# Second expert rows in the final combine: accumulating DMA replaced by a separate load and a VectorE add

A Trainium2 kernel in raw Bass, reviewed for correctness before it was run.

## The reference

~~~python
import numpy as np
import jax
import jax.numpy as jnp
def _softmax(x, axis=-1):
    return jax.nn.softmax(x, axis=axis)
def _gelu(x):
    return jax.nn.gelu(x, approximate=True)
def _silu(x):
    return jax.nn.silu(x)
def _sigmoid(x):
    return jax.nn.sigmoid(x)
def _layernorm(x, axis=-1, eps=1e-05):
    m = jnp.mean(x, axis=axis, keepdims=True)
    v = jnp.var(x, axis=axis, keepdims=True)
    return (x - m) / jnp.sqrt(v + eps)
def _scatter_add(tgt, idx, src, axis=0):
    return tgt.at[idx].add(src)
def _segment_sum(src, seg, n):
    return jax.ops.segment_sum(src, seg, n)
kernel_name = 'mk_adaln_d1_jaxref_r4_5d569c'
def setup_inputs(seed: int=0):
    np.random.seed(seed)
    _w = jnp.asarray
    def _L0_attn_setup():
        import jax, jax.numpy as jnp
        import numpy as np
        HEAD_DIM = 128
        HIDDEN_DIM = 256
        B, S = (4, 1024)
        key = jax.random.key(seed)
        k_x, k_q, k_k, k_v, k_o = jax.random.split(key, 5)
        scale = 1.0 / np.sqrt(HIDDEN_DIM)
        return {'x': jax.random.normal(k_x, (B, S, HIDDEN_DIM), dtype=jnp.float32), 'head_dim_mask': jnp.ones((HEAD_DIM,), dtype=jnp.int32), 'w_q': jax.random.normal(k_q, (HIDDEN_DIM, HEAD_DIM), dtype=jnp.float32) * scale, 'w_k': jax.random.normal(k_k, (HIDDEN_DIM, HEAD_DIM), dtype=jnp.float32) * scale, 'w_v': jax.random.normal(k_v, (HIDDEN_DIM, HEAD_DIM), dtype=jnp.float32) * scale, 'w_o': jax.random.normal(k_o, (HEAD_DIM, HIDDEN_DIM), dtype=jnp.float32) * (1.0 / np.sqrt(HEAD_DIM))}
    _L0_attn_in = _L0_attn_setup()
    def _L0_ffn_setup():
        import jax, jax.numpy as jnp
        import numpy as np
        B, S, H = (2, 512, 256)
        E_ROUTED = 8
        TOP_K = 2
        I = 512
        key = jax.random.key(seed)
        ks = jax.random.split(key, 9)
        s = 0.02
        return {'x': jax.random.normal(ks[0], (B, S, H), dtype=jnp.float32), 'shared_gate': jax.random.normal(ks[1], (I, H), dtype=jnp.float32) * s, 'shared_up': jax.random.normal(ks[2], (I, H), dtype=jnp.float32) * s, 'shared_down': jax.random.normal(ks[3], (H, I), dtype=jnp.float32) * s, 'gate_w': jax.random.normal(ks[4], (E_ROUTED, H, I), dtype=jnp.float32) * s, 'up_w': jax.random.normal(ks[5], (E_ROUTED, H, I), dtype=jnp.float32) * s, 'down_w': jax.random.normal(ks[6], (E_ROUTED, I, H), dtype=jnp.float32) * s, 'router_w': jax.random.normal(ks[7], (E_ROUTED, H), dtype=jnp.float32) * s, 'routing_bias': jnp.zeros((E_ROUTED,), dtype=jnp.float32)}
    _L0_ffn_in = _L0_ffn_setup()
    _L0_c = _w((lambda *s: np.random.randn(*s).astype(np.float32) * 0.05)(4, 256))
    _L0_wmod = _w((lambda *s: np.random.randn(*s).astype(np.float32) * 0.05)(256, 6 * 256) * 256 ** (-0.5))
    _d = {'L0_attn_x': _L0_attn_in['x'], 'L0_attn_head_dim_mask': _L0_attn_in['head_dim_mask'], 'L0_attn_w_q': _L0_attn_in['w_q'], 'L0_attn_w_k': _L0_attn_in['w_k'], 'L0_attn_w_v': _L0_attn_in['w_v'], 'L0_attn_w_o': _L0_attn_in['w_o'], 'L0_ffn_shared_gate': _L0_ffn_in['shared_gate'], 'L0_ffn_shared_up': _L0_ffn_in['shared_up'], 'L0_ffn_shared_down': _L0_ffn_in['shared_down'], 'L0_ffn_gate_w': _L0_ffn_in['gate_w'], 'L0_ffn_up_w': _L0_ffn_in['up_w'], 'L0_ffn_down_w': _L0_ffn_in['down_w'], 'L0_ffn_router_w': _L0_ffn_in['router_w'], 'L0_ffn_routing_bias': _L0_ffn_in['routing_bias'], 'L0_c': _L0_c, 'L0_wmod': _L0_wmod}
    _x0 = _d['L0_attn_x']
    _d['L0_attn_x'] = jax.random.normal(jax.random.fold_in(jax.random.key(seed), 1), (4, 2048, 256), dtype=_x0.dtype)
    del _x0
    return _d
def reference(L0_attn_x, L0_attn_head_dim_mask, L0_attn_w_q, L0_attn_w_k, L0_attn_w_v, L0_attn_w_o, L0_ffn_shared_gate, L0_ffn_shared_up, L0_ffn_shared_down, L0_ffn_gate_w, L0_ffn_up_w, L0_ffn_down_w, L0_ffn_router_w, L0_ffn_routing_bias, L0_c, L0_wmod):
    def _L0_attn_ref(x, head_dim_mask, w_q, w_k, w_v, w_o):
        import jax, jax.numpy as jnp
        import numpy as np
        HEAD_DIM = 128
        HIDDEN_DIM = 256
        B, S = (4, 1024)
        q = jnp.einsum('bsh,hd->bsd', x, w_q)
        k = jnp.einsum('bsh,hd->bsd', x, w_k)
        v = jnp.einsum('bsh,hd->bsd', x, w_v)
        scale = 1.0 / jnp.sqrt(jnp.asarray(HEAD_DIM, dtype=x.dtype))
        scores = jnp.einsum('bqd,bkd->bqk', q, k) * scale
        A = jax.nn.softmax(scores, axis=-1)
        h = jnp.einsum('bqk,bkd->bqd', A, v)
        h = h * head_dim_mask.astype(h.dtype)
        y = jnp.einsum('bsd,dh->bsh', h, w_o)
        return y
    def _L0_ffn_ref(x, shared_gate, shared_up, shared_down, gate_w, up_w, down_w, router_w, routing_bias):
        import jax, jax.numpy as jnp
        import numpy as np
        B, S, H = (2, 512, 256)
        E_ROUTED = 8
        TOP_K = 2
        I = 512
        b, s, h = x.shape
        shared = jnp.einsum('bsi,hi->bsh', jax.nn.silu(jnp.einsum('bsh,ih->bsi', x, shared_gate)) * jnp.einsum('bsh,ih->bsi', x, shared_up), shared_down)
        logits = jnp.einsum('bsh,eh->bse', x, router_w) + routing_bias
        probs = jax.nn.sigmoid(logits)
        scores, indices = jax.lax.top_k(probs, TOP_K)
        scores = scores / jnp.sum(scores, axis=-1, keepdims=True)
        t = b * s
        xf = x.reshape(t, h)
        idx = indices.reshape(t, TOP_K)
        sc = scores.reshape(t, TOP_K)
        w = jnp.zeros((t, E_ROUTED), dtype=x.dtype)
        w = w.at[jnp.arange(t)[:, None], idx].add(sc)
        g = jax.nn.silu(jnp.einsum('th,ehi->tei', xf, gate_w))
        u = jnp.einsum('th,ehi->tei', xf, up_w)
        combined = jnp.einsum('tei,eih,te->th', g * u, down_w, w)
        return shared + combined.reshape(b, s, h)
    x = L0_attn_x
    mod = (_silu(L0_c) @ L0_wmod).reshape(L0_c.shape[0], 6, 1, -1)
    sa, ca, ga, sb, cb, gb = (mod[:, 0], mod[:, 1], mod[:, 2], mod[:, 3], mod[:, 4], mod[:, 5])
    ga = (2 * (ga >= 0) - 1) * jnp.maximum(jnp.abs(ga), 0.25)
    gb = (2 * (gb >= 0) - 1) * jnp.maximum(jnp.abs(gb), 0.25)
    h = _layernorm(x, axis=-1) * (1 + ca) + sa
    x = x + ga * _L0_attn_ref(h, L0_attn_head_dim_mask, L0_attn_w_q, L0_attn_w_k, L0_attn_w_v, L0_attn_w_o)
    h = _layernorm(x, axis=-1) * (1 + cb) + sb
    x = x + gb * _L0_ffn_ref(h, L0_ffn_shared_gate, L0_ffn_shared_up, L0_ffn_shared_down, L0_ffn_gate_w, L0_ffn_up_w, L0_ffn_down_w, L0_ffn_router_w, L0_ffn_routing_bias)
    return x
_drawn_inputs = setup_inputs
def setup_inputs(seed=0):
    import zlib
    import numpy as np
    out = dict(_drawn_inputs(seed))
    spreads = {'L0_ffn_routing_bias': (0.0, 0.8)}
    factors = {'L0_attn_w_q': 3.309,
     'L0_attn_w_k': 3.311,
     'L0_attn_w_v': 3.154,
     'L0_attn_w_o': 3.13,
     'L0_ffn_shared_gate': 8.0,
     'L0_ffn_shared_up': 8.0,
     'L0_ffn_shared_down': 8.0,
     'L0_ffn_gate_w': 8.0,
     'L0_ffn_up_w': 8.0,
     'L0_ffn_down_w': 8.0,
     'L0_ffn_router_w': 8.0,
     'L0_c': 2.892,
     'L0_wmod': 2.89}
    for name, (base, spread) in spreads.items():
        noise = np.random.default_rng([zlib.crc32(name.encode()), seed]).standard_normal(out[name].shape)
        drawn = base * np.exp(spread * noise) if base else spread * noise
        out[name] = jnp.asarray(drawn.astype(out[name].dtype))
    for name, factor in factors.items():
        out[name] = (out[name] * factor).astype(out[name].dtype)
    return out
~~~

## The kernel before

This version passed the check below.

Parts that the change does not touch are left out, as marked.

~~~python
from contextlib import ExitStack
from itertools import chain
import numpy as np
import concourse.bass as bass
from concourse import mybir
F32 = mybir.dt.float32
F32R = mybir.dt.float32r
BF16 = mybir.dt.bfloat16
I32 = mybir.dt.int32
U32 = mybir.dt.uint32
ALU = mybir.AluOpType
ACT = mybir.ActivationFunctionType
AX_X = mybir.AxisListType.X
P = 128
EPS = 1e-5
FLOOR = 0.25
ds = bass.ds
def product(pe, out, l_hi, l_lo, r_hi, r_lo, first=True, last=True):
    pe.matmul(out, l_hi, r_hi, start=first, stop=False)
    pe.matmul(out, l_hi, r_lo, start=False, stop=False)
    return pe.matmul(out, l_lo, r_hi, start=False, stop=last)
def hold(eng, d, semaphore, value):
    eng.wait_ge(semaphore, value)
    eng.sem_inc(d.passed, 1)
def attention_phase(nc, d, x, cT_in, wmod, wqkv, wo, mask, router_w, router_bias):
    NB, S, H = x.shape
    D = P
    HC = H // P
    NT = S // P
    GQ = 256
    NG = S // GQ
    ALL = NB * NG
    SCALE = float(D) ** -0.5
    PAIR = 1024
    HALF = NT // 2
    RING = 3 * HALF
    QS = NG + 1
    with ExitStack() as ctx:
        sb = lambda n, s, t: ctx.enter_context(nc.sbuf_tensor(n, s, t))
        sem = lambda n: ctx.enter_context(nc.semaphore(n))
        s_pair = [ctx.enter_context(nc.psum_tensor(f"s_pair{i}", [P, PAIR], F32)) for i in range(2)]
        t_pair = ctx.enter_context(nc.psum_tensor("t_pair", [P, PAIR], F32))
        o_bank = ctx.enter_context(nc.psum_tensor("o_bank", [P, 512], F32))
        y_bank = ctx.enter_context(nc.psum_tensor("y_bank", [P, 512], F32))
        rows, ident = d.mod_rows, d.ident
        W = d.piece
        region = lambda n, s, t, o: nc.alloc_sbuf_tensor_at(n, s, t, offset=o)
        at = lambda k: d.z_at + 4 * S * k
        kT_hi, kT_lo = ([region(f"{n}{a}", [P, S], F32R, at(4 * a + k)) for a in range(2)]
                        for k, n in enumerate(("kT_hi", "kT_lo")))
        v_hi, v_lo = ([region(f"{n}{a}", [P, NT, D], F32R, at(4 * a + k + 2)) for a in range(2)]
                      for k, n in enumerate(("v_hi", "v_lo")))
        at = lambda k: d.w_shared_at + 4 * k
        XS = region("XS", [P, 3, 2, H], F32, at(0))
# ... lines 55 to 73 left out
        XR = sb("XR", [P, 3, 2, H], F32)
# ... lines 75 to 94 left out
        pT_lo = sb("pT_lo", [P, RING, GQ], F32R)
        early_hi = pT_hi[:, 0:NT, :].rearrange("p (m c) q -> p m c q", c=HC)
        early_lo = pT_lo[:, 0:NT, :].rearrange("p (m c) q -> p m c q", c=HC)
        assert nc.sbuf_base <= d.xT_at
        qT_hi = sb("qT_hi", [P, QS, GQ], F32R)
        qT_lo = sb("qT_lo", [P, QS, GQ], F32R)
        assert nc.sbuf_base >= d.xT_at + 48 * H
        PIECES = len(d.matrices)
# ... lines 103 to 122 left out
        x_v = x.rearrange("b (p t) h -> b p t h", p=P)
        x1_v = d.x1.rearrange("(b p t) h -> b p t h", p=P, t=NT)
        block = ctx.enter_context(nc.Block())
        has_m = lambda m: m < ALL
# ... lines 127 to 148 left out
        def ring(G, k):
            return (NT * G + k) % RING
        def two_tiles(ap):
            return ap.rearrange("p (t d) -> p t d", d=D)
# ... lines 153 to 414 left out
        def _(pe):
# ... lines 416 to 517 left out
            def values(G, h):
# ... lines 519 to 526 left out
                for k in range(HALF * h, HALF * h + HALF):
                    mm = product(pe, o_bank[:, 0:GQ], v_hi[b % 2][:, k, :], v_lo[b % 2][:, k, :],
                                 pT_hi[:, ring(G, k), :], pT_lo[:, ring(G, k), :], k == 0, k == NT - 1)
                if h == 1:
                    mm.then_inc(o_mm, 1)
# ... lines 532 to 761 left out
def inside(n, count):
    return not isinstance(n, int) or 0 <= n < count
def gated_blocks(ctx, nc, d, tag, count, H, I):
    HC, IC = H // P, I // P
    HALF_IC = IC // 2
    f = Namespace()
    sb = lambda n, s, t: ctx.enter_context(nc.sbuf_tensor(f"{tag}_{n}", s, t))
    sem = lambda n: ctx.enter_context(nc.semaphore(f"{tag}_{n}"))
    f.bank = [ctx.enter_context(nc.psum_tensor(f"{tag}_bank{i}", [P, 512], F32)) for i in range(8)]
# ... lines 771 to 793 left out
    def pe_turn_rows(pe, m, columns, rows, ready, value, free=None, taken=0):
        pe.wait_ge(ready, value)
        if free is not None:
            pe.wait_ge(free, taken)
        elif inside(m - 1, count):
# ... lines 799 to 879 left out
def both_halves(d, m, k):
    H = d.row - 4
# ... lines 882 to 897 left out
def turn_rows_of(pe, d, bank, m):
    HC = (d.row - 4) // P
# ... lines 900 to 912 left out
def join_statistics(dve, d, b):
    tb = slice(d.TB * b, d.TB * b + d.TB)
    mean = lambda k: d.stats1[:, tb, 3 * k + 1]
    second = lambda k: d.stats1[:, tb, 3 * k + 2]
    gap, both, squares = d.mean_gap[:, tb], d.mean_sum[:, tb], d.squares[:, tb]
    dve.tensor_tensor(gap, mean(0), mean(1), ALU.subtract).then_inc(d.moments, 1)
    dve.tensor_tensor(both, mean(0), mean(1), ALU.add).then_inc(d.moments, 1)
    dve.tensor_tensor(squares, second(0), second(1), ALU.add).then_inc(d.moments, 1)
    dve.wait_ge(d.moments, 5 * b + 3)
    dve.scalar_tensor_tensor(out=gap, in0=gap, scalar=(d.row - 4) / 4.0, in1=gap,
                             op0=ALU.mult, op1=ALU.mult).then_inc(d.moments, 1)
    dve.wait_ge(d.moments, 5 * b + 4)
    dve.tensor_tensor(squares, squares, gap, ALU.add).then_inc(d.moments, 1)
def deviations(pool, d, b):
    tb = slice(d.TB * b, d.TB * b + d.TB)
    pool.wait_ge(d.moments, 5 * b + 5)
    pool.tensor_scalar(d.mean_gap[:, tb], d.squares[:, tb], 1.0 / (d.row - 4), EPS, ALU.mult, ALU.add
                       ).then_inc(d.rstd_done, 1)
    pool.wait_ge(d.rstd_done, 2 * b + 1)
    pool.tensor_tensor(d.rstd[:, tb], d.mean_gap[:, tb], d.minus_half[:], ALU.pow).then_inc(d.rstd_done, 1)
def offsets(dve, d, first, last):
    tb = slice(d.TB * first, d.TB * last + d.TB)
    dve.wait_ge(d.rstd_done, 2 * last + 2)
    dve.scalar_tensor_tensor(out=d.offset[:, tb], in0=d.mean_sum[:, tb], scalar=-0.5, in1=d.rstd[:, tb],
                             op0=ALU.mult, op1=ALU.mult).then_inc(d.offset_done, 1)
def keep_busy(pe, d, out, n):
    for _ in range(n):
        pe.matmul(out[:, 0:4 * P].rearrange("p (k n) -> p k n", k=4), d.before[:],
                  d.ones[:].unsqueeze(1).to_broadcast([P, 4, P]), start=True, stop=True)
def columns_of(parts, lo_at, o, n):
    return lambda c: parts[:, o + n * c:o + n * c + n], lambda c: parts[:, lo_at + o + n * c:lo_at + o + n * c + n]
def ffn_phase(nc, d, out):
    E, I, W, ROW = d.E, d.I, d.piece, d.row
    H = ROW - 4
    HC, IC = H // P, I // P
    NB, NT, TB = d.NB, d.NT, d.TB
    T = P * NT
    STEPS = d.steps
    ALL = STEPS + d.extra
    B = d.blocks
    NP = d.pairs
    L0 = ALL + 2 * NP
    LATE = NT - ALL
    GROUPS = len(d.groups)
    GS = STEPS // GROUPS
    RING = d.ring
    C = 2
    CHUNKS = NT // C
    SLOTS = 8
    FIRST = 4
    chunk_order, chunks_of = [], []
    resting = iter(range((ALL + FIRST) // C))
    for i in range(LATE):
        chunks_of.append([])
        goal = len(chunk_order) + (0 if i < 4 else 1 if i % 2 and i > 9 else 2)
        if i >= FIRST + 4 and i % 2 == 0:
            chunks_of[i].append((ALL + i - 4) // C)
        while len(chunk_order) + len(chunks_of[i]) < goal:
            chunks_of[i].append(next(resting))
        first = len(chunk_order)
        chunk_order += chunks_of[i]
        chunks_of[i] = list(range(first, len(chunk_order)))
    assert len(chunk_order) == CHUNKS - 2
    chunk_order += [CHUNKS - 1, CHUNKS - 2]
    assert sorted(chunk_order) == list(range(CHUNKS))
    PIECE = I
    PIECES = 4 * W // PIECE
    Z, rows = d.Z, d.mod_rows
    with ExitStack() as ctx:
        sb = lambda n, s, t: ctx.enter_context(nc.sbuf_tensor(n, s, t))
        sem = lambda n: ctx.enter_context(nc.semaphore(n))
        f = gated_blocks(ctx, nc, d, "f", L0 + LATE, H, I)
        w_hi_done, w_lo_done = sem("w_hi_done"), sem("w_lo_done")
        x_bank, l_bank, r_bank = f.bank[3], f.bank[6], f.bank[7]
        rw_both, bias = d.rw_both, d.bias_col
        rw_hi = rw_both[:, :, 0:E]
        spare = d.spare
        SLOT = 2 * GS * ROW
        in_slot = lambda ap: ap.rearrange("p (s t h) -> p s t h", s=2, t=GS)
        of_two = lambda ap: ap.rearrange("p (a n) -> p a n", a=2)
        more, more_at = d.more, d.more_at
        h_rows = d.h_rows = [d.h_rows[0]] + [in_slot(part[:, o:o + SLOT])
                                             for part, o in ((spare, 4 * W), (more, 0), (more, SLOT))]
        early_norm, early_vt, early_gys = (of_two(spare[:, SLOT + 2 * H * k:SLOT + 2 * H * k + 2 * H]) for k in range(3))
        assert SLOT + 6 * H <= 4 * W
        gys = [early_gys, of_two(more[:, 0:2 * H])]
        f.fourth = [nc.alloc_sbuf_tensor_at(n, [P, I], F32R, offset=more_at + 4 * (2 * H + I * k))
                    for k, n in enumerate(("aT_hi3", "aT_lo3"))]
        o = 2 * H + 2 * I
        late_norm = of_two(more[:, o:o + 2 * H])
        assert o + 2 * H <= SLOT
        h = more[:, SLOT:SLOT + 4 * ROW].rearrange("p (s t h) -> p s t h", s=2, t=2)
        o = SLOT + 4 * ROW
        y, late_vt = (of_two(more[:, o + 2 * H * k:o + 2 * H * k + 2 * H]) for k in range(2))
        assert o + 4 * H <= 2 * SLOT
        rstd, offset = d.rstd, d.offset
        ride = sb("ride", [P, 2, 2, 4], F32)
        is_first = sb("is_first", [P, 2, 2], F32)
        score = sb("score", [P, 2, 2], F32)
        goes_to = sb("goes_to", [P, 2, 2], I32)
        slots = d.w_all[:, 0, 0:SLOTS * C * H].bitcast(F32).rearrange("p (r t h) -> p r t h", r=SLOTS, t=C)
        three = lambda n, t=F32: sb(n, [P, GS, 2, E], t)
        logits, probs = three("logits"), three("probs")
        logits_T = sb("logits_T", [2 * E, 4 * P], F32)
        same, coded, pick1, rest, pick2 = (three(n) for n in ("same", "coded", "pick1", "rest", "pick2"))
        chosen_bf = three("chosen_bf", BF16)
        slot = rest
        best1, code1, best2, code2, total, gap, place2 = (
            sb(n, [P, GS, 2], F32) for n in ("best1", "code1", "best2", "code2", "total", "gap", "place2"))
        base = sb("base", [P, GROUPS + 1, E], F32)
        place_i = sb("place_i", [P, 2, NT], I32)
        count = sb("count", [P, E], F32)
        nblocks = sb("nblocks", [P, E], F32)
        ends = sb("ends", [P, E], F32)
        starts = sb("starts", [P, E + 1], F32)
        moved = sb("moved", [P, E + 1], F32)
        jump = sb("jump", [P, E], F32)
        PLAN_GROUP = GROUPS - 4
        behind = h_rows[PLAN_GROUP % RING].rearrange("p s t h -> p (s t h)")[:, 0:B * E].rearrange(
            "p (m e) -> p m e", e=E)
        over = behind[:, 0:d.most, :].rearrange("p m e -> p (m e)").rearrange("p (e m) -> p e m", e=E)
        moved_by = sb("moved_by", [P, B], F32)
        PACKS = NP // 2 + 1
        expert_of = sb("expert_of", [1, B + 1], F32)
        packed = sb("packed", [1, PACKS], F32)
        free_i = sb("free_i", [1, E], I32)
        x_loaded, gate_loaded = d.x_loaded, sem("s_gate_loaded")
        router_split, offset_done = d.router_split, d.offset_done
        norm_done, scaled_done, rows_ready = d.norm_done, d.scaled_done, d.rows_ready
        single_done, vt_done = sem("single_done"), sem("f_vt_done")
        gy_done = sem("gy_done")
        logit_mm, logit_copied, logit_turned = sem("logit_mm"), sem("logit_copied"), sem("logit_turned")
        logit_done, prob_done = sem("logit_done"), sem("prob_done")
        route, rank_mm, placed = sem("route"), sem("rank_mm"), sem("placed")
        sent = [sem(f"sent{i}") for i in range(RING)]
        free_known, padded, plan = sem("free_known"), sem("padded"), sem("plan")
        h_in = [sem("h_in0"), sem("h_in1")]
        y_sent = [sem("y_sent0"), sem("y_sent1")]
        y_copied, ride_done, told = sem("y_copied"), sem("ride_done"), sem("told")
        y_in = [sem(f"y_in{i}") for i in range(SLOTS)]
        y_sum = [sem(f"y_sum{i}") for i in range(SLOTS)]
        gated_done, out_done, stored = sem("gated"), sem("out_done"), sem("stored")
        block = ctx.enter_context(nc.Block())
        CHOSEN = 12
        SCORED = CHOSEN + 6
        ROUTE = SCORED + 6
        PLAN = 20 + E - 1
        ONCE = 16 * 2 * 2 * GS
        LOG_E = E.bit_length() - 1
        shared_weights = [columns_of(d.w_shared, 3 * W, W * k, n) for k, n in enumerate((I, I, H))]
        y_v = d.y_rows[0:2 * T, :].rearrange("(k p t) h -> k p t h", k=2, p=P)
        half = lambda j, par: j // 2 if isinstance(j, int) else (j - par) // 2
        SPLIT_AT = STEPS + 6
        def at(j):
            return slice(j, j + 1) if isinstance(j, int) else ds(j, 1)
        def pairs(eng, step):
            for j in range(4):
                step(j, j % 2)
            with eng.Fori(2, NP // 2 - 1) as i:
                step(2 * i, 0)
                step(2 * i + 1, 1)
            for j in range(NP // 2 * 2 - 2, NP):
                step(j, j % 2)
        def experts(eng, j):
            at_pack = at(j // 2 if isinstance(j, int) else half(j, 0))
            packed = eng.value_load(d.table[0:1, 1, at_pack], min_val=0, max_val=E ** 4 - 1)
            return [(packed >> (LOG_E * k)) & (E - 1) for k in range(4)]
        def raw_half(e, n):
            parts = d.w_all[:, ds(e & 1, 1) if not isinstance(e, int) else slice(e, e + 1), 0:2 * W].bitcast(F32)
            return parts.rearrange("p o (a n) -> p (o a) n", n=I)[:, :, I // 2 * n:I // 2 * n + I // 2]
        def of_half(t, n):
            return t[:, :, I // 2 * n:I // 2 * n + I // 2]
        def place_of(j, par, n):
            return ALL + 2 * j + n, ALL + 2 * par + n
        def home(m):
            return m % 3 if m < ALL else (0, 3, 1, 2)[(m - ALL) % 4]
        def step_of(s):
            return STEPS + s if s < d.extra else L0 + s - d.extra
        def single_norm(s):
            return early_norm[:, s % 2, :] if s < d.extra else late_norm[:, s % 2, :]
        def single_vt(s):
            return early_vt[:, s % 2, :] if s < d.extra else late_vt[:, s % 2, :]
        def shared_count(m):
            return m + 1 if m < ALL else ALL + m - L0 + 1
# ... lines 1097 to 1099 left out
        def _(sp):
# ... lines 1101 to 1103 left out
                for k in range(HC):
                    src = d.mod_d.rearrange("o (b j c p) -> p (o j) c b", b=NB, j=4, c=HC)[:, j + 1, k, :]
                    sp.dma_start(d.mod_cols[:, j, k, :], src, allow_slow_non_contiguous=True).then_inc(gate_loaded, 16)
            for semaphore, value in d.x1_stored:
                sp.wait_ge(semaphore, value)
            for b in range(NB):
                if b not in d.first_half:
                    d.load_rows(sp, b)
            sp.wait_ge(d.s_const, d.n_tables)
            sp.dma_start(d.x_rows[d.spare_row:d.spare_row + 2 * P * E, :].rearrange("(e p) h -> p e h", p=P),
                         d.pad[:].unsqueeze(1).to_broadcast([P, 2 * E, ROW])).then_inc(padded, 16)
            def load_weights(e, k, n):
                o = n * k
                part, at_w = (o // W) % 2, o % W
                src = d.raw[e][part] if o < 2 * W else d.w_parts[(3 + e) // 3, :, part, W * ((3 + e) % 3):W * ((3 + e) % 3) + W]
                sp.dma_start(d.w_all[:, e % 2, o:o + n].bitcast(F32), src[:, at_w:at_w + n]).then_inc(d.w_ready, 16)
            for k in range(4):
                load_weights(0, k, W)
            sp.wait_ge(free_known, 1)
            for e in range(E):
                row = sp.value_load(free_i[0:1, e:e + 1], min_val=0, max_val=d.all_rows - 2 * P)
                sp.dma_start(d.x_rows[ds(row, 2 * P), :].rearrange("(e p) h -> p e h", p=P),
                             d.pad[:].unsqueeze(1).to_broadcast([P, 2, ROW])).then_inc(padded, 16)
            for b in range(NB):
                sp.wait_ge(x_loaded[b], 16)
            sp.wait_ge(gate_loaded, 80)
            sp.wait_ge(plan, PLAN)
            sp.wait_ge(f.xT_mm, ALL)
            sp.wait_ge(gy_done, ALL)
            sp.wait_ge(sent[0], ONCE * (GROUPS // RING))
            sp.wait_ge(d.w_ready, 64)
            for e in range(1, E):
                if e >= 2:
                    end = sp.value_load(d.ends_i[0:1, e - 2:e - 1], min_val=0, max_val=2 * NP)
                    hold(sp, d, f.y_mm, end + ALL)
                for k in range(PIECES):
                    load_weights(e, k, PIECE)
                    sp.wait_ge(d.w_ready, 16 * (PIECES * (e - 1) + k + 1) + 64)
            def load(k):
                n = C * chunk_order[k]
                sp.dma_start(slots[:, k % SLOTS], y_v[0, :, n:n + C, :]).then_inc(y_in[k % SLOTS], 16)
            sp.wait_ge(f.y_mm, L0)
            for t in range(2):
                sp.wait_ge(y_sent[t], 16 * NP)
            for k in range(SLOTS):
                load(k)
            for k in range(CHUNKS):
                if k == CHUNKS - 2:
                    continue
                sp.wait_ge(out_done, k + 1)
                n = C * chunk_order[k]
                sp.dma_start(out[n // TB, :, n % TB:n % TB + C, :], Z[:, d.home(n):d.home(n) + C, :]
                             ).then_inc(stored, 16)
                if k + SLOTS < CHUNKS:
                    load(k + SLOTS)
            n = C * chunk_order[CHUNKS - 2]
            for t in range(C):
                sp.wait_ge(gy_done, ALL + FIRST + t + 1)
                sp.dma_start(out[n // TB, :, n % TB + t, :], Z[:, d.home(n + t), :]).then_inc(stored, 16)
            sp.wait_ge(stored, 16 * (CHUNKS - 1 + C))
        @block.gpsimd
        def _(pool):
            d.set_tables(pool)
            deviations(pool, d, NB - 1)
            for g, (first, size) in enumerate(d.groups):
                pool.wait_ge(rows_ready, first + size)
                pool.wait_ge(placed, 2 * g + 2)
                for i in range(size):
                    for part in range(2):
                        n = STEPS * part + first + i
                        for k in range(2):
                            pool.indirect_dma_start(
                                d.x_rows, bass.IndirectOffsetOnAxis(ap=place_i[:, k, n:n + 1], axis=0),
                                h_rows[g % RING][:, part, i, :], None).then_inc(sent[g % RING], 16)
            pool.wait_ge(padded, 16 * (E + 1))
            pool.wait_ge(plan, PLAN)
            for i in range(RING):
                pool.wait_ge(sent[i], ONCE * (GROUPS // RING))
            def load(j, par):
                row = pool.value_load(d.table[0:1, 0, at(j)], min_val=0, max_val=d.all_rows - 2 * P)
                pool.dma_start(h[:, par, :, :], d.x_rows[ds(row, 2 * P), :].rearrange("(p t) h -> p t h", t=2)
                               ).then_inc(h_in[par], 16)
            def scatter(j, par):
                for t in range(2):
                    if t == 1 or inside(j - 1, NP):
                        hold(pool, d, y_sent[1 - t], 16 * j + 16 * t)
                    hold(pool, d, y_copied, 2 * j + t + 1)
                    pool.indirect_dma_start(d.y_rows, bass.IndirectOffsetOnAxis(ap=goes_to[:, par, t:t + 1], axis=0),
                                            y[:, t, :], None).then_inc(y_sent[t], 16)
            def step(j, par):
                if inside(j + 2, NP):
                    pool.wait_ge(ride_done, j + 1)
                    hold(pool, d, f.xT_mm, 2 * j + ALL + 2)
                    load(j + 2, par)
                if inside(j - 1, NP):
                    scatter(j - 1, 1 - par)
            load(0, 0)
            load(1, 1)
            pairs(pool, step)
            scatter(NP - 1, (NP - 1) % 2)
            for k in range(CHUNKS):
                n = C * chunk_order[k]
                pool.wait_ge(y_in[k % SLOTS], 16 * (k // SLOTS + 1))
                pool.dma_start(slots[:, k % SLOTS], y_v[1, :, n:n + C, :], accum_op=ALU.add
                               ).then_inc(y_sum[k % SLOTS], 16)
        @block.scalar
        def _(act):
            def normalise(m):
                if m % TB == 0:
                    act.wait_ge(offset_done, m // TB + 1)
                    for k in (m // TB, m // TB + NB // 2):
                        act.wait_ge(x_loaded[k], 16)
                g = m // GS
                if m % GS == 0 and g >= RING:
                    act.wait_ge(sent[g % RING], ONCE * (g // RING))
                normalise_rows(act, d, m)
            def normalise_single(s):
                if s >= 2:
                    act.wait_ge(f.xT_mm, step_of(s - 2) + 1)
                n = STEPS + s
                act.activation(single_norm(s), Z[:, d.home(n), :], ACT.Identity, scale=rstd[:, n:n + 1],
                               bias=offset[:, n:n + 1]).then_inc(single_done, 1)
            def single_high(s):
                m = step_of(s)
                b = (STEPS + s) // TB
                act.wait_ge(f.xT_mm, m + 1)
                if s == 0:
                    act.wait_ge(gate_loaded, 80)
                if s >= 2:
                    act.wait_ge(f.xT_lo_done, step_of(s - 2) + 1)
                for c in range(HC):
                    act.activation(single_vt(s)[:, P * c:P * c + P], x_bank[:, P * c:P * c + P], ACT.Identity,
                                   scale=d.mod_cols[:, 1, c, b:b + 1], bias=d.mod_cols[:, 0, c, b:b + 1]
                                   ).then_inc(vt_done, 1)
                act.wait_ge(vt_done, HC * s + HC)
                act.activation(f.pair_rows(f.xT_hi, m), single_vt(s).rearrange("p (c t) -> p c t", t=P),
                               ACT.Copy).then_inc(f.xT_hi_done, 1)
            def split_high(j, n, e):
                if isinstance(e, int):
                    act.wait_ge(sent[1], ONCE * (GROUPS // RING))
                    act.wait_ge(d.w_ready, 64)
                else:
                    act.wait_ge(f.up_mm, 2 * j + (ALL + n - 1))
# ... lines 1247 to 1281 left out
            def step(j, par):
# ... lines 1283 to 1302 left out
                if inside(j - 1, NP):
                    output(j - 1, 1 - par, 1)
                if not inside(j + 1, NP):
                    single_high(d.extra + 1)
                f.act_silu(act, m1)
# ... lines 1308 to 1322 left out
        def _(pe):
# ... lines 1324 to 1357 left out
            def turn(m):
# ... lines 1359 to 1362 left out
                else:
                    s = tile_of(m) - STEPS
                    after_single = s not in (0, d.extra)
                    f.pe_turn_rows(pe, m, HC, lambda c: single_norm(s)[:, P * c:P * c + P], single_done, s + 1,
                                   vt_done if after_single else None, HC * s)
# ... lines 1368 to 1370 left out
            def down_two(j, par, e):
                m, k = place_of(j, par, 0)
                columns = lambda o: lambda c: d.w_all[:, ds(e & 1, 1), o + H * c:o + H * c + H]
                pe.wait_ge(f.aT_lo_done, m + 2)
                for t in range(2):
# ... lines 1376 to 1447 left out
        def _(dve):
# ... lines 1449 to 1525 left out
            def routing(n):
                g, i = (n - GS + 1) // GS, (n - GS + 1) % GS
                if 0 <= g < GROUPS and not (g == GROUPS - 1 and i == 3):
                    (choose_first, choose_second, scores, place)[i](g)
                if g == GROUPS - 1 and i == 2:
# ... lines 1531 to 1557 left out
            def plan_experts():
                op(dve.tensor_reduce(expert_of[:, 1:], behind[0:1, :, 0:E - 1], AX_X, ALU.add))
                by_pair = expert_of[:].rearrange("o (i two) -> o i two", two=2)
                digit = [by_pair[:, 0:PACKS, 0], by_pair[:, 0:PACKS, 1],
                         by_pair[:, 1:PACKS + 1, 0], by_pair[:, 1:PACKS + 1, 1]]
                so_far = digit[3]
                for k in (2, 1, 0):
                    op(dve.scalar_tensor_tensor(out=packed[:], in0=so_far, scalar=float(E), in1=digit[k],
                                                op0=ALU.mult, op1=ALU.add))
                    so_far = packed[:]
                op(dve.tensor_copy(d.table[:, 1, 0:PACKS], packed[:]))
            def plan_moves():
                op(dve.tensor_tensor(behind, behind, jump[:].unsqueeze(1).to_broadcast([P, B, E]), ALU.mult))
            def plan_rows():
                op(dve.tensor_reduce(moved_by[:], behind, AX_X, ALU.add))
                op(dve.tensor_tensor(d.block_rows[:], c.own_rows[:],
                                     moved_by[:, 0:NP].unsqueeze(2).to_broadcast([P, NP, 2]), ALU.add))
                op(dve.tensor_copy(d.table[:, 0, 0:NP], d.block_rows[0:1, :, 0]))
                op(dve.tensor_tensor(d.ends_i[:], ends[0:1], ends[0:1], ALU.add))
                assert p[0] == PLAN, p[0]
            def rides(j, par):
                if inside(j - 2, NP):
                    dve.wait_ge(told, 4 * j - 4)
                dve.wait_ge(h_in[par], 16 * half(j, par) + 16)
                dve.tensor_copy(ride[:, par, :, :], h[:, par, :, H:H + 4]).then_inc(ride_done, 1)
            def tell(j, par):
                dve.wait_ge(ride_done, j + 1)
                if inside(j - 2, NP):
                    hold(dve, d, y_sent[1], 16 * j - 16)
                rows_of = d.block_rows[:, at(j), :].rearrange("p o t -> p (o t)")
                dve.tensor_tensor(is_first[:, par, :], ride[:, par, :, 1], rows_of, ALU.is_equal).then_inc(told, 1)
                dve.wait_ge(told, 4 * j + 1)
                dve.scalar_tensor_tensor(out=goes_to[:, par, :], in0=is_first[:, par, :], scalar=-float(T),
                                         in1=ride[:, par, :, 0], op0=ALU.mult, op1=ALU.add).then_inc(told, 1)
                dve.tensor_tensor(score[:, par, :], is_first[:, par, :], ride[:, par, :, 3], ALU.mult).then_inc(told, 1)
                dve.wait_ge(told, 4 * j + 3)
                dve.tensor_tensor(score[:, par, :], score[:, par, :], ride[:, par, :, 2], ALU.add).then_inc(told, 1)
            def split_low(j, n, e):
                dve.wait_ge(w_hi_done, 2 * j + n + 1)
                dve.tensor_tensor(of_half(d.w_cur_lo, n), raw_half(e, n), of_half(d.w_cur_hi, n).bitcast(F32),
                                  ALU.subtract).then_inc(w_lo_done, 1)
            def gate_chunk(k):
                dve.wait_ge(y_sum[k % SLOTS], 16 * (k // SLOTS + 1))
                c = chunk_order[k]
                if ALL + FIRST <= C * c < NT - C:
                    dve.wait_ge(f.y_out, shared_count(L0 + C * c + C - 1 - ALL))
                gate = rows[:, C * c // TB, 0:H].unsqueeze(1).to_broadcast([P, C, H])
                dve.tensor_tensor(slots[:, k % SLOTS], slots[:, k % SLOTS], gate, ALU.mult).then_inc(gated_done, 1)
            def output_chunk(k):
                n = C * chunk_order[k]
                own = Z[:, d.home(n):d.home(n) + C, :]
                dve.wait_ge(gy_done, min(ALL + FIRST, max(ALL, n + C)))
                dve.wait_ge(gated_done, k + 1)
                dve.tensor_tensor(own, own, slots[:, k % SLOTS], ALU.add).then_inc(out_done, 1)
            def add_late(i):
                k = chunk_order.index((ALL + i) // C)
                m = L0 + i
                dve.wait_ge(f.y_mm, m + 1)
                dve.wait_ge(y_sum[k % SLOTS], 16 * (k // SLOTS + 1))
                part = slots[:, k % SLOTS, (ALL + i) % C, :]
                dve.tensor_tensor(part, f.y_bank[m % 2][:, 0:H], part, ALU.add).then_inc(f.y_out, 1)
            dve.tensor_copy(base[:, 0, :], d.first_row[:, 0:E]).then_inc(d.base_set, 1)
            scale(2)
            shift(2)
            d.last_statistics()
            dve.wait_ge(d.stats1_done, NT)
            join_statistics(dve, d, NB - 1)
            for n in range(ALL):
                if n == 2:
                    offsets(dve, d, NB - 1, NB - 1)
                if n + 3 < STEPS:
                    scale(n + 3)
                if n >= 3:
                    gated(n - 3)
                if n + 3 < STEPS:
                    shift(n + 3)
                if n >= 3:
                    shared_out(n - 3)
                if n >= 1:
                    f.dve_pair_products_low(dve, n - 1, home(n - 1))
                if n + 2 < STEPS:
                    f.dve_both_low(dve, n + 2, n + 2)
                elif n + 2 < ALL:
                    single_low(n + 2 - STEPS)
                elif n + 1 == ALL:
                    rides(0, 0)
                    f.dve_two_low(dve, ALL, ALL // 2 % 2)
                routing(n)
                if n == STEPS + 1:
                    dve.tensor_copy(free_i[:], base[0:1, GROUPS, :]).then_inc(free_known, 1)
                f.dve_products(dve, n, f.up_home(n))
                if n in (SPLIT_AT, SPLIT_AT + 1):
                    split_low(0, n - SPLIT_AT, 0)
                if n < STEPS and n % 2 == 0:
                    add_logits(n)
                if n == STEPS + 2:
                    plan_counts()
                if n == STEPS + 3:
                    plan_ends()
                    plan_starts()
                if n == STEPS + 4:
# ... lines 1659 to 1694 left out
            for i in range(LATE):
                m = L0 + i
                if 3 <= i < 3 + FIRST:
                    gated(m - 3)
                    shared_out(m - 3)
# ... lines 1700 to 1719 left out
def constants(nc, d, sb, sem, E, NBLK):
# ... lines 1721 to 1747 left out
    def set_tables(pool):
        H = d.row - 4
# ... lines 1750 to 1753 left out
        pool.iota(c.own_rows[:], pattern=[[2 * P, d.pairs], [1, 2]], base=0, channel_multiplier=2,
                  allow_small_or_imprecise_dtypes=True).then_inc(d.s_const, 1)
        count(d.tokens[:], 1, d.NT, P * d.NT, d.NT)
        pool.memset(d.pad[:, 0:H], 0.0).then_inc(d.s_const, 1)
        count(d.pad[:, H:H + 1], 1, 1, 2 * P * d.NT, 1)
        pool.memset(d.pad[:, H + 1:H + 2], -1.0).then_inc(d.s_const, 1)
        pool.memset(d.pad[:, H + 2:H + 4], 0.0).then_inc(d.s_const, 1)
# ... lines 1761 to 1763 left out
def layer(nc, x, mask, cT_in, wmod, wqkv, wo, shared_gate, shared_up, shared_down, router_w, router_bias,
          gate_w, up_w, down_w, out):
    d = Namespace()
    NB, S, H = x.shape
    E = router_w.shape[2]
    T = NB * S
    TOP = 2
    d.NB, d.NT, d.E = NB, T // P, E
    d.capacity = T + 2 * P
    d.spare_row = E * d.capacity
# ... lines 1774 to 1777 left out
    I = shared_gate.shape[2]
# ... lines 1779 to 1787 left out
    d.x1 = nc.dram_tensor("x1", (T, H), F32, kind="Internal").ap()
    d.x_rows = nc.dram_tensor("x_rows", (d.all_rows, d.row), F32, kind="Internal").ap()
    d.mod_d = nc.dram_tensor("mod_d", (1, NB * 4 * H), F32, kind="Internal").ap()
    d.y_rows = nc.dram_tensor("y_rows", (TOP * T + P, H), F32, kind="Internal").ap()
    d.w_parts = nc.dram_tensor("w_parts", ((E + 5) // 3, P, 2, 3 * d.piece), F32, kind="Internal").ap()
# ... lines 1793 to 1796 left out
    with ExitStack() as ctx:
        sb = lambda n, s, t: ctx.enter_context(nc.sbuf_tensor(n, s, t))
        sem = lambda n: ctx.enter_context(nc.semaphore(n))
# ... lines 1800 to 1842 left out
        W = d.piece
        sb("w_block", [P, 12 * W], F32)
        at = nc.sbuf_base - 48 * W
        assert at == base
        d.w_all = nc.alloc_sbuf_tensor_at("w_all", [P, 2, 4 * W], F32R, offset=at)
        d.w_cur_hi, d.w_cur_lo = (nc.alloc_sbuf_tensor_at(n, [P, 2 * H // P, I], F32R, offset=at + 8 * W * k)
                                  for k, n in ((4, "w_cur_hi"), (5, "w_cur_lo")))
# ... lines 1850 to 1854 left out
        d.consts.own_rows = sb("own_rows", [P, d.pairs, 2], F32)
        d.tokens = sb("tokens", [P, d.NT], F32)
        d.pad = sb("pad", [P, d.row], F32)
        d.block_rows = sb("block_rows", [P, d.pairs, 2], F32)
# ... lines 1859 to 1862 left out
def kernel(**inputs):
# ... lines 1864 to 1867 left out
    H = a["wmod"].shape[0]
    E, _, I = a["ffn_gate_w"].shape
# ... lines 1870 to 1890 left out
    aps = [nc.dram_tensor(f"in_{k}", v.shape, mybir.dt.from_np(v.dtype), kind="ExternalInput").ap()
           for k, v in arrays.items()]
    out = nc.dram_tensor("out_0", a["attn_x"].shape, F32, kind="ExternalOutput").ap()
# ... lines 1894 to 1897 left out
~~~

## The change

The last stage adds two expert rows per token to the residual. Until now the second row was added by an accumulating DMA from the GpSimd queue, which could start only after the first row's load had landed. The change loads both rows side by side from the SP queue, the second into the other half of `w_all`, which the expert weights no longer need by then. VectorE adds the two before the gate multiply or, for late tiles, before the shared result is added. `BESIDE` selects which slots work this way, here all eight.

~~~diff
--- before.py
+++ after.py
@@ -958,8 +958,9 @@
     RING = d.ring
     C = 2
     CHUNKS = NT // C
     SLOTS = 8
+    BESIDE = range(8)
     FIRST = 4
     chunk_order, chunks_of = [], []
     resting = iter(range((ALL + FIRST) // C))
     for i in range(LATE):
@@ -1009,9 +1010,10 @@
         ride = sb("ride", [P, 2, 2, 4], F32)
         is_first = sb("is_first", [P, 2, 2], F32)
         score = sb("score", [P, 2, 2], F32)
         goes_to = sb("goes_to", [P, 2, 2], I32)
-        slots = d.w_all[:, 0, 0:SLOTS * C * H].bitcast(F32).rearrange("p (r t h) -> p r t h", r=SLOTS, t=C)
+        in_slots = lambda e: d.w_all[:, e, 0:SLOTS * C * H].bitcast(F32).rearrange("p (r t h) -> p r t h", r=SLOTS, t=C)
+        slots, second = in_slots(0), in_slots(1)
         three = lambda n, t=F32: sb(n, [P, GS, 2, E], t)
         logits, probs = three("logits"), three("probs")
         logits_T = sb("logits_T", [2 * E, 4 * P], F32)
         same, coded, pick1, rest, pick2 = (three(n) for n in ("same", "coded", "pick1", "rest", "pick2"))
@@ -1051,8 +1053,9 @@
         y_copied, ride_done, told = sem("y_copied"), sem("ride_done"), sem("told")
         y_in = [sem(f"y_in{i}") for i in range(SLOTS)]
         y_sum = [sem(f"y_sum{i}") for i in range(SLOTS)]
         gated_done, out_done, stored = sem("gated"), sem("out_done"), sem("stored")
+        second_added = sem("second_added")
         block = ctx.enter_context(nc.Block())
         CHOSEN = 12
         SCORED = CHOSEN + 6
         ROUTE = SCORED + 6
@@ -1141,8 +1144,10 @@
                     sp.wait_ge(d.w_ready, 16 * (PIECES * (e - 1) + k + 1) + 64)
             def load(k):
                 n = C * chunk_order[k]
                 sp.dma_start(slots[:, k % SLOTS], y_v[0, :, n:n + C, :]).then_inc(y_in[k % SLOTS], 16)
+                if k % SLOTS in BESIDE:
+                    sp.dma_start(second[:, k % SLOTS], y_v[1, :, n:n + C, :]).then_inc(y_sum[k % SLOTS], 16)
             sp.wait_ge(f.y_mm, L0)
             for t in range(2):
                 sp.wait_ge(y_sent[t], 16 * NP)
             for k in range(SLOTS):
@@ -1201,8 +1206,10 @@
             load(1, 1)
             pairs(pool, step)
             scatter(NP - 1, (NP - 1) % 2)
             for k in range(CHUNKS):
+                if k % SLOTS in BESIDE:
+                    continue
                 n = C * chunk_order[k]
                 pool.wait_ge(y_in[k % SLOTS], 16 * (k // SLOTS + 1))
                 pool.dma_start(slots[:, k % SLOTS], y_v[1, :, n:n + C, :], accum_op=ALU.add
                                ).then_inc(y_sum[k % SLOTS], 16)
@@ -1595,9 +1602,20 @@
             def split_low(j, n, e):
                 dve.wait_ge(w_hi_done, 2 * j + n + 1)
                 dve.tensor_tensor(of_half(d.w_cur_lo, n), raw_half(e, n), of_half(d.w_cur_hi, n).bitcast(F32),
                                   ALU.subtract).then_inc(w_lo_done, 1)
+            added = [0]
+            def add_second(k):
+                if k % SLOTS in BESIDE:
+                    dve.wait_ge(y_in[k % SLOTS], 16 * (k // SLOTS + 1))
+                    dve.wait_ge(y_sum[k % SLOTS], 16 * (k // SLOTS + 1))
+                    dve.tensor_tensor(slots[:, k % SLOTS], slots[:, k % SLOTS], second[:, k % SLOTS],
+                                      ALU.add).then_inc(second_added, 1)
+                    added[0] += 1
+                    dve.wait_ge(second_added, added[0])
             def gate_chunk(k):
+                if not ALL + FIRST <= C * chunk_order[k] < NT - C:
+                    add_second(k)
                 dve.wait_ge(y_sum[k % SLOTS], 16 * (k // SLOTS + 1))
                 c = chunk_order[k]
                 if ALL + FIRST <= C * c < NT - C:
                     dve.wait_ge(f.y_out, shared_count(L0 + C * c + C - 1 - ALL))
@@ -1613,8 +1631,10 @@
                 k = chunk_order.index((ALL + i) // C)
                 m = L0 + i
                 dve.wait_ge(f.y_mm, m + 1)
                 dve.wait_ge(y_sum[k % SLOTS], 16 * (k // SLOTS + 1))
+                if (ALL + i) % C == 0:
+                    add_second(k)
                 part = slots[:, k % SLOTS, (ALL + i) % C, :]
                 dve.tensor_tensor(part, f.y_bank[m % 2][:, 0:H], part, ALU.add).then_inc(f.y_out, 1)
             dve.tensor_copy(base[:, 0, :], d.first_row[:, 0:E]).then_inc(d.base_set, 1)
             scale(2)
~~~

## The check

The check is the build for the chip, then a run in the instruction-level simulator with its race detector on. The run must end, and the outputs must be finite and agree with the reference within bounds. The ways it can end:

A. it passes
B. a data race: two accesses to the same memory (SBUF, PSUM or DRAM) that nothing orders, a PSUM bank conflict among them
C. a semaphore race: a wait that different increments can meet, or an increment or clear that is not ordered with a wait and can change what the wait sees
D. deadlock or hang: instructions wait on each other for ever, whether the build finds the cycle, the simulator stops, or the run times out
E. NaN or inf turns up in an output or on the way
F. wrong values: finite, but they differ from the reference by more than the check allows
G. a read of memory that was never written or still holds another tile's data, or an access out of bounds
H. the build refuses the kernel: no space, an operand or instruction that the hardware rules do not allow, or a check of the builder such as low-precision accumulation
I. the chip stops the program with an error

## The review, before the run

**Space of `second`.** The assertions and the gate/up/down layout fit `W = 1024`. `SLOTS * C * H` is 8·2·256 = 4096 = `4 * W`, so `in_slots(1)` fills exactly `w_all[:, 1]`. Source and destination are both [P, 2, 256] in F32, so no cast is asked of the SP queue.

**Earlier users of `w_all[:, 1]`.** This is the place that deserves the least trust, because before the change only half 0 was reused.
- Weight DMAs of odd experts: SP waits on `d.w_ready` after every piece, so expert 7 has landed before SP reaches the combine.
- PE reads of down weights: padding blocks use expert 7, so half 1 is in use up to the last pair. `sp.wait_ge(f.y_mm, L0)` with `L0 = ALL + 2 * NP` covers every pair.
- ACT and VectorE reads through `raw_half`: ACT's split leads to `w_hi_done`, VectorE's to `w_lo_done`, then come the PE products and finally `y_mm`. The order holds transitively. The PE wait is elided, but the data dependence needs it.
- The `spare` buffers (`early_norm`, `early_vt`, `early_gys`, some `h_rows`) appear to lie here, judging by the waits before expert 1 is loaded. Those waits (`f.xT_mm`, `gy_done`, `sent[0]`) retire them. Late tiles have `late_norm`, `late_vt` and `gys[1]` in `more`. Late PE work uses `w_shared`.

**DRAM.** `y_v[1]` is now read by SP. Both `y_sent[t] >= 16 * NP` waits precede the first `load`, so all scatters to both halves of `y_rows` have landed.

**Semaphores.** `y_in[i]` and `y_sum[i]` are each raised by 16 per trip, by different DMAs. The GpSimd loop skips every k, so `y_sum` has no second producer. The reload of a slot follows `sp.wait_ge(out_done, k + 1)`. Out of `output_chunk(k)` the chain runs back through `gated_done`, the gate and `add_second`, so both slot buffers have been read and both waits for trip k have passed. No two trips share a semaphore in flight.

**`second_added`.** It is raised only by VectorE. `added[0]` follows emission order, and these calls are unrolled Python, so each wait matches its own increment. The sum is therefore visible before the gate, or before either `add_late` tile reads it.

**Each chunk added exactly once.** The schedule assertions are consistent with NT = 64, ALL = 42 and LATE = 22: 12 chunks at i = 4..9 plus 18 at i = 10..21 give the required 30.
- Chunks 0..22 and chunk 31 fail `ALL + FIRST <= C * c < NT - C` and add in `gate_chunk`.
- Chunks 23..30 add in `add_late`, where `(ALL + i) % C == 0` picks the even tile, which comes first.
- Chunk 31 holds tiles 62 and 63. SP stores them on `gy_done`, which indicates the `gated`/`shared_out` path and no `add_late`. A second add would need `add_late` there, and the existing gate condition excludes it.

**Deadlock.** VectorE already waited on `y_sum` at the same places. The new `y_in` wait is met by a DMA issued just before. For example, k = 8 (chunk 23) needs `out_done >= 1`, from k = 0, gated at i = 4 before the adds for tile ALL + 4. SP's order of stores and reloads is unchanged.

**Operands and numerics.** The add has two SBUF inputs starting at partition 0, runs in place at equal addresses and stays fp32. The VectorE page of the Trainium skill warns that same-engine reads after writes need a semaphore; here there is one. The arithmetic is y0 + y1 as before, so tolerance is unaffected.

**Remaining doubt.** The elided late loop could call `gate_chunk` or `add_late` in an unexpected way, or some late buffer could sit in `spare`.

Chances: A 85%, B 6%, C 2%, D 2%, E 0.5%, F 3%, G 0.5%, H 0.8%, I 0.2%.

Forecast: A

## The result

The version passed the check. It also gave the right result on a Trainium2 chip.

## An earlier try

An earlier version of this change deadlocked:

~~~text
DeadlockException: Deadlock detected!
simulate(): machine quiescent with 9 timeline(s) still parked — deadlock:
  core 0 I-11306: parked on SemWait { wait: SyncWait { sync_type: semaphore, id: 176, ant_name: Some("f_prod_done"), wait_mode: sem_ge_imm, wait_value: Some(192), wait_reg: None }, receive_overhead_ns: 8 }
  core 0 I-11308: parked on DeviceAcquire { device: Engine { engine: Activation, component: WAIT_STAGE }, role: OTHER, parts: DeviceParts { mask: 65535, mode: 0 } }
  core 0 I-15492: parked on SemWait { wait: SyncWait { sync_type: semaphore, id: 123, ant_name: Some("xT_lo_done"), wait_mode: sem_ge_imm, wait_value: Some(194), wait_reg: None }, receive_overhead_ns: 12 }
  core 0 I-17990: parked on SemWait { wait: SyncWait { sync_type: semaphore, id: 229, ant_name: Some("second_added"), wait_mode: sem_ge_imm, wait_value: Some(9), wait_reg: None }, receive_overhead_ns: 7 }
  core 0 I-17992: parked on DeviceAcquire { device: Engine { engine: DVE, component: WAIT_STAGE }, role: OTHER, parts: DeviceParts { mask: 65535, mode: 0 } }
[cut]
~~~

From that version to this one:

~~~diff
--- before.py
+++ after.py
@@ -1597,26 +1597,27 @@
                 dve.scalar_tensor_tensor(out=goes_to[:, par, :], in0=is_first[:, par, :], scalar=-float(T),
                                          in1=ride[:, par, :, 0], op0=ALU.mult, op1=ALU.add).then_inc(told, 1)
                 dve.tensor_tensor(score[:, par, :], is_first[:, par, :], ride[:, par, :, 3], ALU.mult).then_inc(told, 1)
                 dve.wait_ge(told, 4 * j + 3)
                 dve.tensor_tensor(score[:, par, :], score[:, par, :], ride[:, par, :, 2], ALU.add).then_inc(told, 1)
             def split_low(j, n, e):
                 dve.wait_ge(w_hi_done, 2 * j + n + 1)
                 dve.tensor_tensor(of_half(d.w_cur_lo, n), raw_half(e, n), of_half(d.w_cur_hi, n).bitcast(F32),
                                   ALU.subtract).then_inc(w_lo_done, 1)
-            ADDED = [sum(j % SLOTS in BESIDE for j in range(k)) for k in range(CHUNKS + 1)]
+            added = [0]
             def add_second(k):
                 if k % SLOTS in BESIDE:
                     dve.wait_ge(y_in[k % SLOTS], 16 * (k // SLOTS + 1))
                     dve.wait_ge(y_sum[k % SLOTS], 16 * (k // SLOTS + 1))
                     dve.tensor_tensor(slots[:, k % SLOTS], slots[:, k % SLOTS], second[:, k % SLOTS],
                                       ALU.add).then_inc(second_added, 1)
-                    dve.wait_ge(second_added, ADDED[k + 1])
+                    added[0] += 1
+                    dve.wait_ge(second_added, added[0])
             def gate_chunk(k):
                 if not ALL + FIRST <= C * chunk_order[k] < NT - C:
                     add_second(k)
                 dve.wait_ge(y_sum[k % SLOTS], 16 * (k // SLOTS + 1))
                 c = chunk_order[k]
                 if ALL + FIRST <= C * c < NT - C:
                     dve.wait_ge(f.y_out, shared_count(L0 + C * c + C - 1 - ALL))
                 gate = rows[:, C * c // TB, 0:H].unsqueeze(1).to_broadcast([P, C, H])
                 dve.tensor_tensor(slots[:, k % SLOTS], slots[:, k % SLOTS], gate, ALU.mult).then_inc(gated_done, 1)
~~~

## Which parts matter

Each of these was run through the same check:

- the change without its part at lines 1145 to 1145 (from `sp.wait_ge(f.y_mm, L0)`) of the kernel before: deadlocked ("DeadlockException: Deadlock detected! / simulate(): machine quiescent with 7 timeline(s) still parked — deadlock: /   core 0 I-11250: parked on SemWait { wait: SyncWait { sync_type: semaphore, id: 176, ant_name: Some("f_prod_done"), wait_mode: sem_ge_imm, wait_value: Some(190), wait_reg: None }, receive_overhead_ns: 8 }")
- the change without its part at lines 1599 to 1617 (from `def gate_chunk(k):`) of the kernel before: gave wrong values ("output 0 (4, 2048, 256): relative error 3.541e-01 (under 2e-2 is asked for); farthest at (3, 100, 77): -2.1916239261627197 for 8.096412658691406")

## Why

The weak point of this change is the count behind `second_added`, and the earlier try decides it.

**The count.** With `BESIDE = range(8)`, every slot takes part, so the earlier `ADDED[k + 1]` equals k + 1. That is right only if the adds run in order of k, and they do not.

The assertions on `chunk_order` hold with LATE = 22 and ALL = 42. Trips 4 to 7 of the schedule then give k = 0 to 7, which are chunks 0 to 7. Trip 8 first appends chunk (42 + 8 − 4) // 2 = 23, so k = 8 is chunk 23. That chunk holds tiles 46 and 47. It meets `ALL + FIRST <= C * chunk_order[k] < NT - C`, so it is added in `add_late(4)`, not in `gate_chunk(8)`.

The failed run shows a wait for `second_added` at 9, a value that only k = 8 asks for. All of k = 0 to 7 add in `gate_chunk`, and each of those adds is followed by its own wait. The stuck wait therefore stands earlier in VectorE's stream than at least one of the eight. VectorE alone raises the semaphore, so it waited for its own later instructions. The ScalarE and `xT_lo_done` waits in the message fit engines starved behind it, though the printed lines do not name every link.

The present lines, `added[0] += 1` and `dve.wait_ge(second_added, added[0])`, count calls as they are emitted. Each wait therefore asks for exactly the increments before it in the same stream.

**The producer of `y_sum`.** The GpSimd loop now skips every k with `continue`, so the SP load into `second` is the only source of `y_sum`. The run without that load deadlocked, as VectorE's `y_sum` waits can then never be met.

**The first row.** Formerly the accumulating DMA was issued after a wait on `y_in`, so `y_sum` implied that both rows had landed. With two independent loads the second is no longer issued after a wait on `y_in`. `add_second` waits on both semaphores for this reason. Dropping its `y_in` wait would leave VectorE with no wait on the first row's own load. That was not run alone: the run without the VectorE part also lacked this wait and was reported for wrong values.

**One add per chunk.** `gate_chunk` adds where the late condition is false, and `add_late` adds where `(ALL + i) % C == 0`. Chunks 23 to 30 are late; 0 to 22 and 31 are not. Without the VectorE part the relative error was 3.541e-01, so the run confirms that the second row is needed. Adding a chunk in both places would also give wrong values (not run).

**Reuse of the buffers.** SP reloads a slot after `sp.wait_ge(out_done, k + 1)`. `output_chunk` waits on `gated_done`, the gate follows the add, and so both halves have been read by then.

**The other half of `w_all`.** The weights' last readers lie behind `sp.wait_ge(f.y_mm, L0)`, since `L0 = ALL + 2 * NP` includes every pair. The scatters into `y_rows` lie behind `sp.wait_ge(y_sent[t], 16 * NP)`. The race detector found nothing there.

**Not settled.** No run removed the wait on `second_added` alone, so its need rests on reasoning. The place where `add_late` is called is left out, so the exact trip of the old stall is not counted out. Where `d.spare` lies is not printed either. Whether the change saves time is not shown.

## On a chip

The chip gave the right result, but a right result on a chip samples few of the orders in which the two loads of a slot can land. The reads of the add do not rest on that order, because `add_second` waits for a full trip's 16 on both `y_in` and `y_sum`, and a slot is reloaded only after `out_done` for its earlier trip; the Trainium skill's page "DMA: Bandwidth & Descriptors" says that only the full count means the data has landed. Nothing shown says how a chip would behave without the `second_added` wait in this kernel.

## The review in hindsight

The forecast was right. The deciding step was "`added[0]` follows emission order, and these calls are unrolled Python, so each wait matches its own increment." The earlier try failed at exactly this count, because its wait was indexed by k.

The review also worked out that chunk 23 sits at k = 8 and that late chunks add in `add_late`. It did not ask whether the adds run in k order. The failed run shows that they do not, which is why a count indexed by k cannot serve and the running counter does.

"No two trips share a semaphore in flight" and the reload chain through `out_done` and `gated_done` agree with the pass. The hedge on `spare` was fair, as its definition is left out.

## What to carry to other kernels

When one engine waits on a semaphore that it alone raises, check the value against the increments that run before the wait in its own stream; an index from another schedule can ask for work that stands later in the same stream. When a chained DMA is split into two independent loads, look for waits that relied on the second implying the first, and wait on both. When a producer is moved to another queue, check that every wait on its semaphore still has a producer and that the old producer no longer raises it.
